# A change to a kernel

A Trainium2 kernel in Tile for eight cores. Each change is traced through the code before it is run; then its result is given, and at the end why.

## The inputs

From the reference program:

~~~python
kernel_name = 'mk_adj_resnorm_d1_adj_r2_6009de'
_drawn_inputs = setup_float32
def setup_float32(seed: int=0):
    np.random.seed(seed)
    _w = jnp.asarray
    def _rec_inputs():
        import jax
        import jax.numpy as jnp
        _gk = jax.random.key(0)
        x = -0.0005207 + 1.001 * jax.random.normal(jax.random.fold_in(_gk, 1), (3327, 128), jnp.float32)
        _a = jax.random.bernoulli(jax.random.fold_in(_gk, 2), 0.00240457, (3327, 3327))
        _a = jnp.logical_or(_a, jnp.eye(3327, dtype=bool))
        _af = _a.astype(jnp.float32)
        _af = _af * jax.random.uniform(jax.random.fold_in(_gk, 3), (3327, 3327), jnp.float32, 0.05, 1)
        adj = _af
        return (x, adj)
    x, adj = _rec_inputs()
    def _L0_gnn_setup():
        import jax, jax.numpy as jnp
        import numpy as np
        D_IN = 128
        D_ATTN = 64
        STEPS = 2
        TOP_P = 0.9
        TAU = 1.0
        LN_EPS = 1e-05
        N_NODES = 4096
        def _top_p_attention(X, W1, W2, W3):
            q = X @ W1.T @ W2.T
            k = X @ W3.T
            logits = q @ k.T / TAU
            probs = jax.nn.softmax(logits, axis=-1)
            idx = jnp.argsort(-probs, axis=-1)
            sp = jnp.take_along_axis(probs, idx, axis=-1)
            cs = jnp.cumsum(sp, axis=-1)
            keep_sorted = cs - sp < TOP_P
            rows = jnp.arange(probs.shape[0])[:, None]
            mask = jnp.zeros(probs.shape, dtype=bool).at[rows, idx].set(keep_sorted)
            A = probs * mask
            return A / jnp.maximum(A.sum(-1, keepdims=True), 1e-12)
        key = jax.random.key(0)
        ks = jax.random.split(key, 8)
        N, d, da, steps = (N_NODES, D_IN, D_ATTN, STEPS)
        X = jax.random.normal(ks[0], (N, d), dtype=jnp.float32)
        S = jax.random.uniform(ks[1], (N, N), dtype=jnp.float32)
        W1 = jax.random.normal(ks[2], (da, d), dtype=jnp.float32) / np.sqrt(d)
        W2 = jax.random.normal(ks[3], (da, da), dtype=jnp.float32) / np.sqrt(da)
        W3 = jax.random.normal(ks[4], (da, d), dtype=jnp.float32) / np.sqrt(d)
        U1 = jax.random.normal(ks[5], (steps, d, d), dtype=jnp.float32) / np.sqrt(d)
        U2 = jax.random.normal(ks[6], (steps, d, d), dtype=jnp.float32) / np.sqrt(d)
        ln_g = jnp.ones((d,), dtype=jnp.float32)
        ln_b = jnp.zeros((d,), dtype=jnp.float32)
        return {'X': X, 'S': S, 'W1': W1, 'W2': W2, 'W3': W3, 'U1': U1, 'U2': U2, 'ln_g': ln_g, 'ln_b': ln_b}
    _L0_gnn_all = _L0_gnn_setup()
    _L0_gnn_in = {k: v for k, v in _L0_gnn_all.items() if k in ('W1', 'W2', 'W3', 'U1', 'U2', 'ln_g', 'ln_b')}
    del _L0_gnn_all
    return {'x': x, 'adj': adj, 'L0_gnn_W1': _L0_gnn_in['W1'], 'L0_gnn_W2': _L0_gnn_in['W2'], 'L0_gnn_W3': _L0_gnn_in['W3'], 'L0_gnn_U1': _L0_gnn_in['U1'], 'L0_gnn_U2': _L0_gnn_in['U2'], 'L0_gnn_ln_g': _L0_gnn_in['ln_g'], 'L0_gnn_ln_b': _L0_gnn_in['ln_b']}
def setup_float32(seed=0):
    import zlib
    import numpy as np
    out = dict(_drawn_inputs(seed))
    spreads = {'L0_gnn_ln_g': (1.0, 0.2), 'L0_gnn_ln_b': (0.0, 0.1)}
    factors = {}
    for name, (base, spread) in spreads.items():
        noise = np.random.default_rng([zlib.crc32(name.encode()), seed]).standard_normal(out[name].shape)
        drawn = base * np.exp(spread * noise) if base else spread * noise
        out[name] = jnp.asarray(drawn.astype(out[name].dtype))
    for name, factor in factors.items():
        out[name] = (out[name] * factor).astype(out[name].dtype)
    return out
def setup_inputs():
    return {k: jnp.asarray(v).astype(jnp.bfloat16) for k, v in setup_float32(0).items()}
~~~

## The kernel

This version passes the check below. Parts that the changes do not touch are left out, as marked.

~~~python
from contextlib import ExitStack
import concourse.bass as bass
import concourse.tile as tile
from concourse import mybir
from concourse.masks import make_identity, make_upper_triangular
F32 = mybir.dt.float32
BF16 = mybir.dt.bfloat16
F16 = mybir.dt.float16
I32 = mybir.dt.int32
ALU = mybir.AluOpType
ACTF = mybir.ActivationFunctionType
AX = mybir.AxisListType
ENG = mybir.EngineType
N = 3327
R = 416
NP = 3328
CW = 208
BITS = 10
HBITS = 9
LOG_LO = -10.43
LOG_SPAN = 10.5
LO_VAL = 2.954e-05
SLACK = 0.0085
AUG = 256.0
HSCALE = 16384.0
LN_HSCALE = 9.704060527839234
GATHERS = ((), (0,), (1,), (), (3,), (4, 2), (), (6,), (7, 5), (), (9,), (10, 8), (11, 12))
FILL = [
    ((1, 2), (3, 4), (0,)),
    ((4, 3), (5, 6), (1, 2, 3)),
    ((5, 6), (7, 8), (4,)),
    ((7, 8), (9, 10), (5, 6)),
    ((9, 10), (11, 12), (8, 7)),
    ((12, 11), (), (9, 11, 10)),
    ((), (), (12,)),
]
DVE_MULT = (3, 8, 11)
BASES = [c * R for c in range(7)] + [N - R]
ITILES = [(384, 32), (0, 128), (128, 128), (256, 128)]
def input_shard_spec():
    return {}
def kernel(tc, ins, outs):
    nc = tc.nc
    x, adj = ins["x"], ins["adj"]
    W1, W2, W3 = ins["L0_gnn_W1"], ins["L0_gnn_W2"], ins["L0_gnn_W3"]
    U1, U2 = ins["L0_gnn_U1"], ins["L0_gnn_U2"]
    ln_g, ln_b = ins["L0_gnn_ln_g"], ins["L0_gnn_ln_b"]
    out = outs[0]
    with ExitStack() as st:
        cp = st.enter_context(tc.tile_pool(name="const", bufs=1))
        wk = st.enter_context(tc.tile_pool(name="work", bufs=5))
        sm = st.enter_context(tc.tile_pool(name="small", bufs=4))
        psA = st.enter_context(tc.tile_pool(name="psA", bufs=2, space=bass.MemoryType.PSUM))
        psH = st.enter_context(tc.tile_pool(name="psH", bufs=1, space=bass.MemoryType.PSUM))
        psB = st.enter_context(tc.tile_pool(name="psB", bufs=2, space=bass.MemoryType.PSUM))
        def ct(name, shape, dt=BF16):
            return cp.tile(shape, dt, name=name)
        def big():
            return psA.tile([128, 2, 512], F32, name="big")
        def hbig():
            return psH.tile([128, 2, 512], F32, name="hbig")
        def bank():
            return psB.tile([128, 512], F32, name="acc")
        def one(ap):
            return ap.rearrange("p (o r) -> p o r", o=1)
        why = "rank in 0..7 gives 0..2911"
        XT = ct("XT", [128, NP])
        W1s = ct("W1s", [64, 128])
        W2s = ct("W2s", [64, 64])
        W3s = ct("W3s", [64, 128])
        xo = ct("xo", [128, 4, 130])
        nc.scalar.dma_start(W3s[:], W3[:, :])
        nc.scalar.dma_start(W2s[:], W2[:, :])
        nc.scalar.dma_start(W1s[:], W1[:, :])
        nc.sync.dma_start_transpose(out=one(XT[:, 0:1248]), in_=x[0:1248, :])
        nc.sync.dma_start_transpose(out=one(XT[:, 1248:2912]), in_=x[1248:2912, :])
        nc.sync.dma_start_transpose(out=one(XT[:, 2912:NP]), in_=x[N - R:N, :])
        nc.scalar.preload_act_table_set("natural_log_exp_and_others")
        pida = nc.scalar.partition_id()
        basea = nc.s_assert_within(nc.scalar.snap(pida * R - (pida + 1) // 8), 0, N - R, skip_runtime_bounds_check_because=why)
        XO = ct("XO", [128, R])
        nc.scalar.dma_start_transpose(out=one(XO[:]), in_=x[bass.ds(basea, R), :])
        nc.scalar.dma_start(xo[:, 1:4, 0:128], x[bass.ds(basea, 384), :].rearrange("(s p) d -> p s d", p=128))
        nc.scalar.dma_start(xo[0:32, 0, 0:128], x[bass.ds(basea + 384, 32), :])
        pid = nc.sync.partition_id()
        base = nc.s_assert_within(nc.sync.snap(pid * R - (pid + 1) // 8), 0, N - R, skip_runtime_bounds_check_because=why)
        psched = ExitStack()
        psched.enter_context(tc.manual_schedule(engines={ENG.Pool}))
        kT = [ct("kT0", [128, 8, R], F16), ct("kT1", [128, 8, R], F16)]
        qT = [ct("qT0", [128, R], F16), ct("qT1", [128, R], F16)]
        kL = [ct("kL0", [128, 256], F16), ct("kL1", [128, 256], F16)]
        W3T = ct("W3T", [128, 128])
        nc.vector.memset(W3T[:, 64:128], 0.0)
        WqT = ct("WqT", [128, 128], F16)
        nc.vector.memset(WqT[:, 64:128], 0.0)
        negone = ct("negone", [128, 1], F32)
# ... lines 97 to 99 left out
        make_identity(nc, ident[:])
        kb = ct("kb", [128, 1], F32)
        nc.gpsimd.memset(kb[:], 0.0)
        nc.gpsimd.memset(kb[64:67, :], -wstep)
        nc.gpsimd.memset(kb[64:66, :], AUG)
        nc.gpsimd.memset(xo[32:64, 0, :], 0.0)
        nc.gpsimd.memset(xo[64:128, 0, :], 0.0)
        nc.gpsimd.memset(xo[:, :, 128:129], 1.0)
        nc.gpsimd.memset(xo[:, 1:4, 129:130], 0.0)
        nc.gpsimd.memset(xo[0:32, 0, 129:130], 0.0)
        identH = ct("identH", [128, 128], F16)
        nc.gpsimd.tensor_copy(identH[:], ident[:])
        identF = ct("identF", [128, 128], F32)
# ... lines 113 to 122 left out
        nc.gpsimd.memset(zz[:, 0], 1.0)
        qaug = [ct("qaug0", [128, 4, 67], F16), ct("qaug1", [128, 4, 67], F16)]
        zero1 = ct("zero1", [1, 512])
        nc.gpsimd.memset(zero1[:], 0.0)
# ... lines 127 to 130 left out
        def halves(dt=F32):
            return [psA.tile([128, 2, 512 if dt is F32 else 1024], dt, name="big") for _ in range(2)]
        def project(dst, w, src):
            pa, pb = halves()
            m = w.shape[1]
            nc.tensor.matmul(pa[0:m, 0, 0:256], w, src[:, 0:256], start=True, stop=True)
            nc.tensor.matmul(pb[0:m, 0, 0:R - 256], w, src[:, 256:R], start=True, stop=True)
            nc.vector.tensor_copy(dst[0:m, 0:256], pa[0:m, 0, 0:256])
            nc.scalar.copy(dst[0:m, 256:R], pb[0:m, 0, 0:R - 256])
        def transposed(rows, dst, evac=None):
            if evac is None:
                pa, pb = halves(BF16)
            else:
                pa = pb = psA.tile([128, 2, 1024], BF16, name="big")
            for i in (1, 2, 3, 0):
                o, m = ITILES[i]
                p, o2 = (pa, o) if pa is pb or o < 256 else (pb, o - 256)
                nc.tensor.transpose(p[:, 0, o2:o2 + m], rows(i), ident[0:m, 0:m])
            if evac is None:
                nc.vector.tensor_copy(dst[:, 0:256], pa[:, 0, 0:256])
                nc.scalar.copy(dst[:, 256:R], pb[:, 0, 0:R - 256])
            else:
                evac(dst[:, 0:R], pa[:, 0, 0:R])
        with tc.manual_schedule(engines={ENG.PE, ENG.DVE, ENG.Activation}):
            pw = psB.tile([128, 1024], BF16, name="acc")
            nc.tensor.transpose(pw[:, 64:128], W3s[:], ident[0:64, 0:64])
            nc.vector.tensor_copy(W3T[:, 0:64], pw[:, 64:128])
            pks = [big(), big(), hbig()]
            def kchunk(c):
                nc.tensor.matmul(pks[c // 2][:, c % 2, 0:R], W3T[:], XT[:, R * c:R * c + R], start=True, stop=True)
            for c in range(3):
                kchunk(c)
            nc.tensor.transpose(pw[0:64, 0:64], W2s[:], ident[0:64, 0:64])
            W2T = ct("W2T", [64, 64])
            nc.vector.tensor_copy(W2T[:], pw[0:64, 0:64])
            nc.vector.tensor_scalar(kT[0][:, 0:2, :], pks[0][:, :, 0:R], kb[:], None, op0=ALU.add)
            kchunk(3)
            pw2_ = bank()
            nc.tensor.matmul(pw2_[:, 0:64], W1s[:], W2T[:], start=True, stop=True)
            nc.scalar.copy(WqT[:, 0:64], pw2_[:, 0:64])
            nc.scalar.activation(kT[0][:, 2:4, :], pks[1][:, :, 0:R], ACTF.Identity, bias=kb[:])
            kchunk(4)
            kchunk(5)
            nc.vector.tensor_scalar(kT[0][:, 4:6, :], pks[2][:, :, 0:R], kb[:], None, op0=ALU.add)
            pq = bank()
            nc.tensor.matmul(pq[:, 0:R], WqT[:], XO[:], start=True, stop=True)
            nc.scalar.copy(qT[0][:], pq[:, 0:R])
            pks.append(big())
            kchunk(6)
            kchunk(7)
            nc.scalar.activation(kT[0][:, 6:8, :], pks[3][:, :, 0:R], ACTF.Identity, bias=kb[:])
        rT = ct("rT", [128, 25, R])
        rTl = ct("rTl", [128, 9, R])
        for c in range(8):
            b = BASES[c]
            nc.sync.dma_start_transpose(out=rT[:, 3 * c:3 * c + 3, :], in_=adj[bass.ds(base, R), b:b + 384])
            o = b + 384 - 32 * (c % 4)
            nc.sync.dma_start_transpose(out=rTl[:, c:c + 1, :], in_=adj[bass.ds(base, R), o:o + 128])
        U1T = ct("U1T", [128, 256])
        U2T = ct("U2T", [128, 256])
        nc.sync.dma_start_transpose(out=one(U1T[:]), in_=U1[:, :, :].rearrange("n a b -> (n a) b"))
        nc.sync.dma_start_transpose(out=one(U2T[:]), in_=U2[:, :, :].rearrange("n a b -> (n a) b"))
        xp = ct("xp", [128, 3, 128])
        nc.sync.dma_start(xp[:].rearrange("p s d -> p (s d)"), x[bass.ds(base, 384), :].rearrange("(p s) d -> p (s d)", s=3))
        gb = ct("gb", [128, 2, 128])
        nc.sync.dma_start(gb[:, 0, :], ln_g[:].rearrange("(o d) -> o d", o=1).broadcast_to([128, 128]))
        nc.sync.dma_start(gb[:, 1, :], ln_b[:].rearrange("(o d) -> o d", o=1).broadcast_to([128, 128]))
        iota1 = ct("iota1", [128, 2, 64], F16)
        nc.gpsimd.iota(iota1[:], pattern=[[0, 2], [1, 64]], base=1, channel_multiplier=0, allow_small_or_imprecise_dtypes=True)
        tri = ct("tri", [128, 128])
        make_upper_triangular(nc, tri[:], val=1.0, diag=False)
        onesB = ct("onesB", [128, 128])
        nc.gpsimd.memset(onesB[:], 1.0)
        onesH = ct("onesH", [64, 128], F16)
        nc.gpsimd.memset(onesH[:], 1.0)
        valid = ct("valid", [128, 4], F32)
# ... lines 207 to 217 left out
        J = ct("J", [128, 128], F16)
        nc.gpsimd.tensor_tensor(J[:, 0:64], identF[:, 0:64], identF[:, 64:128], op=ALU.add)
        nc.gpsimd.tensor_copy(J[:, 64:128], J[:, 0:64])
        nc.gpsimd.memset(qaug[0][32:64, 0, :], 0.0)
        for a in (kL[0][:], kL[1][:], kT[1][:].rearrange("p c l -> p (c l)")):
            nc.gpsimd.memset(a[64:128, :], 0.0)
            nc.gpsimd.memset(a[64:67, :], -wstep)
            nc.gpsimd.memset(a[64:66, :], AUG)
        ams = [ct(f"am{i}", [128, 2 * R], F16) for i in range(5)]
        nc.gpsimd.memset(rT[:, 24, :], 0.0)
        nc.gpsimd.memset(rTl[:, 8, :], 0.0)
# ... lines 229 to 233 left out
        nc.gpsimd.memset(payL[:, :, 129:130], 0.0)
        kTl = ct("kTl", [64, R], F16)
        XAT = [ct("XAT0", [128, 512]), ct("XAT1", [128, 512])]
        XFT = [ct("XFT0", [128, 512]), ct("XFT1", [128, 512])]
        for a in XAT + XFT:
            nc.gpsimd.memset(a[:, R:], 0.0)
        for c in range(7):
# ... lines 241 to 244 left out
        nc.gpsimd.dma_start(xg1[:, 22:24, 0:128], x[b + 128:b + 384, :].rearrange("(s p) d -> p s d", p=128))
        nc.gpsimd.dma_start(xg1[0:128, 24, 0:128], x[0:1664, :].rearrange("(c l) d -> c l d", l=R)[:, 384:416, :])
        nc.gpsimd.dma_start(xg1[0:96, 25, 0:128], x[1664:2912, :].rearrange("(c l) d -> c l d", l=R)[:, 384:416, :])
        nc.gpsimd.dma_start(xg1[96:128, 25, 0:128], x[N - 32:N, :])
        rest = [ct("rest0", [128, 8, 130]), ct("rest1", [128, 8, 130])]
        for a in rest:
            nc.gpsimd.memset(a[:], 0.0)
        for c in range(8):
            r = 32 * (c % 4)
            nc.gpsimd.tensor_copy(rest[0][r:r + 32, c, :], xg1[r:r + 32, 24 + c // 4, :])
        junkV = [ct(f"junkV{i}", [128, 128], BF16) for i in range(4)]
        junkA = ct("junkA", [128, 2, R], BF16)
        junkR = ct("junkR", [128, 4 * R], BF16)
        junkH = ct("junkH", [128, 4 * R], BF16)
        cexp = ct("cexp", [128, 4, 16, 8], F32)
        Eh = ct("Eh", [128, 4, R], F32)
        EhT = ct("EhT", [128, 26, 64], F16)
        amh = ct("amh", [128, 26, 64], F16)
        negm = ct("negm", [128, 4], F32)
        nbt = ct("nbt", [128, 4], F32)
        Tz = ct("Tz", [128, 4], F32)
        nbp = ct("nbp", [128, 4], F32)
        nbk = ct("nbk", [128, 4], F32)
        lof = ct("lof", [128, 4], F32)
        tcl = ct("tcl", [128, 4], F32)
        flag = ct("flag", [128, 4], F32)
        flagB = ct("flagB", [128, 4])
        keepf = ct("keepf", [128, 4], F32)
        rkf = ct("rkf", [128, 4], F16)
        cntI = ct("cntI", [1, 1], I32)
        brk = ct("brk", [128, 2, 4], F32)
        sc4 = ct("sc4", [128, 4, 4])
        diag = ct("diag", [128, 4, 128], F16)
        rscale = ct("rscale", [128, R], F32)
        zrow = [ct("zrow0", [1, 390]), ct("zrow1", [1, 390])]
        Pt = ct("Pt", [128, 4, 128], F16)
        PT = ct("PT", [64, 512], F16)
        nc.gpsimd.memset(PT[:, R:], 0.0)
        qhT = ct("qhT", [128, 64], F16)
        nc.gpsimd.memset(qhT[64:128, :], 0.0)
        thr = ct("thr", [128, 64], F16)
        xht = ct("xht", [128, 64])
        hrow = ct("hrow", [64, 128])
        groups = [list(range(8))]
        def slot_k(n, s, k=128):
            if s < 24:
                o = (s // 3) * R + 128 * (s % 3)
                return kT[n][:].rearrange("p c l -> p (c l)")[0:k, o:o + 128]
            return kL[n][0:k, 128 * (s - 24):128 * (s - 24) + 128]
        def logits(dst, rows, lhs, kc, c):
            last = c == 7
            nc.tensor.matmul(dst, lhs, kc, start=True, stop=not last)
            if last:
                nc.tensor.matmul(dst[:, 0:1], ones1[:, 0:rows], neg1[:], start=False, stop=True)
        def acc_tiles(zr, banks):
            accM, accL = banks
            for a in banks:
                nc.tensor.matmul(a[:, 0:260], zero1[:, 0:128], zr[:, 0:260], start=True, stop=False)
            return accM, accL, [accM[:, 0:130], accM[:, 130:260], accL[:, 0:130], accL[:, 130:260]]
        def dens(accs, floor):
            accM, accL = accs
            d = sm.tile([128, 4], F32, name="d")
            for h, a in enumerate(accs):
                nc.vector.tensor_scalar(d[:, 2 * h:2 * h + 2], a[:, 0:260].rearrange("p (t f) -> p t f", t=2)[:, :, 128], floor, None, op0=ALU.max)
            nc.vector.reciprocal(d[:], d[:])
            return d, [accM[0:32, 0:128], accM[:, 130:258], accL[:, 0:128], accL[:, 130:258]]
        def accumulate(acc, s, lhs, rhs):
            for i, (o, m) in enumerate(ITILES):
                nc.tensor.matmul(acc[i], lhs(o), rhs, start=False, stop=(s == 25 and i % 2 == 1))
        def diffuse(n, xs, rest, own):
            accM, accL, acc = acc_tiles(zrow[n], (bank(), bank()))
            for i, (o, m) in enumerate(ITILES):
                nc.tensor.matmul(acc[i], ident[0:m, :], own(i), start=False, stop=False)
            rf = rT[:].rearrange("p s l -> p (s l)")
            lf = rTl[:].rearrange("p s l -> p (s l)")
            for s in range(24):
                accumulate(acc, s, lambda o: rf[:, R * s + o:R * s + o + 128], xs(s))
            for c in range(8):
                for i, (o, m) in enumerate(ITILES):
                    nc.tensor.matmul(acc[i], lf[:, R * c + o:R * c + o + 128], rest[:, c, :], start=False, stop=(c == 7 and i % 2 == 1))
            return accM, accL
        def finishF(accs, pay, state=None, part=(0, 1, 2, 3)):
            if state is None or "dF" not in state:
                d, acc = dens(accs, 1e-30)
                if state is not None:
                    state["dF"] = (d, acc)
            else:
                d, acc = state["dF"]
            for i in part:
                m = ITILES[i][1]
                nc.scalar.activation(pay(i), acc[i], ACTF.Copy, scale=d[0:m, i:i + 1])
        def row_phase(n, xs, rest, own):
            kc, q = kT[n], qT[n]
            GA, GC = slice(0, 3), slice(3, 4)
            def mx(gs, k):
                nc.vector.tensor_reduce(out=negm[:, gs], in_=nmx[:, gs, :], op=ALU.min, axis=AX.X)
                dz = sm.tile([128, k, 4], F32, name=f"dz{k}")
                nc.vector.tensor_tensor(dz[:], negm[:, gs].unsqueeze(2).broadcast_to([128, k, 4]), nmx[:, gs, :], op=ALU.subtract)
                return dz
            def zsum(gs, k, dz):
                nc.vector.tensor_tensor(dz[:], dz[:], zz[:, gs, :], op=ALU.mult)
                zt = sm.tile([128, k], F32, name=f"zt{k}")
                nc.vector.tensor_reduce(out=zt[:], in_=dz[:], op=ALU.add, axis=AX.X)
                nc.vector.tensor_scalar(Tz[:, gs], zt[:], 0.9, None, op0=ALU.mult)
                return zt
            pis, fds = {}, {}
            bias = {2: negone}
            def setup(g0, k):
                pis[g0] = sm.tile([128, k], F32, name=f"pi{g0}")
                nc.gpsimd.tensor_scalar(pis[g0][:], negm[:, g0:g0 + k], -1.0, LOG_LO + LOG_SPAN / 2, op0=ALU.mult, op1=ALU.add)
            def aug(gs):
                nc.gpsimd.tensor_scalar(nbk[:, gs], negm[:, gs], 1.0 / wstep, -LOG_LO / wstep, op0=ALU.mult, op1=ALU.add)
                nc.gpsimd.tensor_scalar(nbp[:, gs], negm[:, gs], 1.0 / AUG, -LOG_LO / AUG, op0=ALU.mult, op1=ALU.add)
                nc.gpsimd.tensor_copy(qaug[n][:, gs, 64], nbp[:, gs])
                nc.gpsimd.tensor_tensor(qaug[n][:, gs, 65], nbp[:, gs], qaug[n][:, gs, 64], op=ALU.subtract)
            def probe(g0, k, fd=None):
                if fd is None:
                    fd = sm.tile([128, k], F32, name=f"fd{g0}")
                fds[g0] = fd
                for j in range(k):
                    t = g0 + j
                    nc.vector.scalar_tensor_tensor(
                        junkV[t][:], cand[:, t, :, :].rearrange("p c e -> p (c e)"), pis[g0][:, j:j + 1],
                        cexp[:, t, :, :].rearrange("p c e -> p (c e)"), op0=ALU.is_gt, op1=ALU.mult, accum_out=fd[:, j:j + 1])
            def step(g0, k, b):
# ... lines 370 to 372 left out
                np_ = sm.tile([128, k], F32, name=f"pi{g0}")
                if k == 1:
                    sg = sm.tile([128, 1], F32, name=f"sg{g0}")
                    nc.scalar.activation(sg[:], fds[g0][:], ACTF.Sign, bias=bias[g0][:])
                    nc.scalar.activation(np_[:], sg[:], ACTF.Identity, bias=pi[:], scale=w / 2)
                else:
                    pm = sm.tile([128, k], F32, name=f"pm{g0}")
                    nc.gpsimd.tensor_scalar(pm[:], pi[:], -(w if last else w / 2), None, op0=ALU.add)
                    bw = sm.tile([128, k], F32, name=f"bw{g0}")
# ... lines 382 to 386 left out
            with tc.manual_schedule(engines={ENG.PE, ENG.DVE, ENG.Activation}):
                pk4 = sm.tile([128, 34], F32, name="pk4")
                later = {}
                def finish(t, g, pl):
                    if t == 0:
                        nc.vector.tensor_reduce(out=pk4[:, 32:33], in_=pk4[:, 0:32], op=ALU.max, axis=AX.X, negate=True)
                        nc.scalar.activation(junkA[:], pl[:, :, 0:R], ACTF.Exp, bias=pk4[:, 32:33], scale=1.0, accum_out=pk4[:, 33:34])
                        return
                    nc.vector.tensor_reduce(out=nmx[:, t, g:g + 1], in_=cand[:, t, 4 * g:4 * g + 4, 0], op=ALU.max, axis=AX.X, negate=True)
                    nc.scalar.activation(junkA[:], pl[:, :, 0:R], ACTF.Exp, bias=nmx[:, t, g:g + 1], scale=1.0,
                                         accum_out=zz[:, t, g:g + 1])
                    if t == 1 and g == 3:
                        p3 = bank()
                        for j in range(4):
                            nc.tensor.matmul(p3[0:32, 34 * j:34 * j + 34], identF[:, 32 * j:32 * j + 32], pk4[:], start=True, stop=True)
                        p3v = p3[0:32, 0:136].rearrange("p (c e) -> p c e", c=4)
                        nc.scalar.copy(cand[0:32, 0, :, :].rearrange("p (c f) e -> p c (f e)", c=4), p3v[:, :, 0:32])
                        nc.scalar.copy(nmx[0:32, 0, :], p3v[:, :, 32])
                        nc.scalar.copy(zz[0:32, 0, :], p3v[:, :, 33])
                    elif t == 2 and g == 1:
                        pr_ = bank()
                        for i, (o, m) in enumerate(ITILES):
                            nc.tensor.matmul(pr_[0:m, 64 * i:64 * i + 64], q[0:64, o:o + m], identH[0:64, 0:64], start=True, stop=True)
                        nc.scalar.copy(qaug[n][:, 1:4, 0:64], pr_[:, 64:256].rearrange("p (t d) -> p t d", t=3))
                        nc.scalar.copy(qaug[n][0:32, 0, 0:64], pr_[0:32, 0:64])
                    elif t == 3 and g == 0:
                        later["dz"] = mx(GA, 3)
                        nc.scalar.activation(later["dz"][:], later["dz"][:], ACTF.Exp)
                        setup(0, 2)
                        setup(2, 1)
                        aug(GA)
                    elif t == 3 and g == 1:
                        zsum(GA, 3, later["dz"])
                        later["ln"] = sm.tile([128, 3], F32, name="lnT")
                        nc.scalar.activation(later["ln"][:], Tz[:, GA], ACTF.Ln)
                    elif t == 3 and g == 2:
                        nc.vector.tensor_tensor(nbt[:, GA], negm[:, GA], later["ln"][:], op=ALU.subtract)
                        for j in range(3):
                            nc.scalar.activation(cexp[:, j, :, :], cand[:, j, :, :], ACTF.Exp, bias=nbt[:, j:j + 1], scale=1.0)
# ... lines 426 to 449 left out
                for b in range(BITS):
                    if b + 1 == BITS:
                        w = LOG_SPAN / 2 ** BITS
                        fd2 = sm.tile([128, 2], F32, name="fd23")
                        pm2 = sm.tile([128, 2], F32, name="pm23")
                        bw2 = sm.tile([128, 2], F32, name="bw23")
# ... lines 456 to 470 left out
                    if b == 0:
                        zt = zsum(GC, 1, dzC)
                        bias[3] = sm.tile([128, 1], F32, name="nTz")
# ... lines 474 to 491 left out
        def ranks(pr):
            nc.tensor.matmul(pr[:, 0:4], tri[:], flagB[:], start=True, stop=False)
            for j in range(1, 4):
                nc.tensor.matmul(pr[:, j:4], onesB[:], flagB[:, 0:4 - j], start=False, stop=(j == 3))
            for j in range(4):
                nc.tensor.matmul(pr[:, 8:9], onesB[:], flagB[:, j:j + 1], start=(j == 0), stop=(j == 3))
            nc.scalar.activation(sc4[:, 0:2, :], brk[:], ACTF.Exp)
            nc.vector.tensor_copy(sc4[:, 2, :], Tz[:])
            nc.vector.scalar_tensor_tensor(rkf[:], pr[:, 0:4], 1.0, flagB[:], op0=ALU.add, op1=ALU.mult)
            nc.vector.tensor_tensor(sc4[:, 3, :], Tz[:], sc4[:, 2, :], op=ALU.subtract)
        def counts(pr):
            nc.vector.tensor_copy(cntI[:], pr[0:1, 8:9])
        class Scales:
            def __init__(self):
                self.fl = sm.tile([128, 4], F32, name="fl")
                self.es = sm.tile([128, 4], F32, name="es")
            def probes(self, ts):
                for t in ts:
                    nc.vector.scalar_tensor_tensor(
                        junkV[t][:], cand[:, t, :, :].rearrange("p c e -> p (c e)"), lof[:, t:t + 1],
                        cexp[:, t, :, :].rearrange("p c e -> p (c e)"), op0=ALU.is_gt, op1=ALU.mult, accum_out=self.fl[:, t:t + 1])
            def shift(self):
                sh = sm.tile([128, 4], F32, name="sh")
                nc.vector.tensor_tensor(sh[:], lof[:], negm[:], op=ALU.add)
                nc.vector.tensor_scalar(keepf[:], flagB[:], -1.0, HSCALE, op0=ALU.add, op1=ALU.mult)
                nc.scalar.activation(self.es[:], sh[:], ACTF.Exp)
            def total(self):
                nc.vector.tensor_tensor(self.fl[:, 0:3], self.fl[:, 0:3], Tz[:, 0:3], op=ALU.mult)
            def floor(self):
                nc.vector.tensor_scalar(self.fl[:], self.fl[:], 1e-12, -1.0, op0=ALU.max, op1=ALU.mult)
            def invert(self):
                nc.vector.reciprocal(self.fl[:], self.fl[:])
            def keep(self):
                nc.vector.tensor_tensor(self.es[:], self.es[:], keepf[:], op=ALU.mult)
            def finish(self):
                nc.vector.tensor_tensor(self.fl[:], self.fl[:], self.es[:], op=ALU.mult)
            def diagonals(self, pool):
                for t, (o, m) in enumerate(ITILES):
                    if pool:
                        nc.gpsimd.tensor_scalar(diag[:, t, :], identH[:], self.fl[:, t:t + 1], None, op0=ALU.mult)
                    else:
                        nc.scalar.activation(diag[:, t, :], identH[:], ACTF.Copy, scale=self.fl[:, t:t + 1])
            def spread(self, ps):
                for t, (o, m) in enumerate(ITILES):
                    nc.tensor.matmul(ps[:, o:o + m], onesB[0:m, :], diag[0:m, t, 0:m], start=True, stop=True)
                nc.scalar.activation(rscale[:], ps[:, 0:R], ACTF.Copy, scale=1.0 / HSCALE)
        def main_pass(n, xs, alloc_acc):
            state, tiles = {}, {}
            def front(sp, alloc=big):
                pl = alloc()
                for h in range(2):
                    nc.tensor.matmul(pl[:, h, 0:R], slot_k(n, 2 * sp + h), qT[n][:], start=True, stop=True)
                ep = wk.tile([128, 2 * R], F16, name="ep")
                nc.scalar.activation(ep[:].rearrange("p (h l) -> p h l", h=2), pl[:, :, 0:R], ACTF.Exp)
                tiles[sp] = ep
            def compare(sp):
                mk = wk.tile([128, 2 * R], F16, name="mk")
                nc.vector.tensor_scalar(mk[:], tiles[sp][:], 1.0, None, op0=ALU.is_ge)
                tiles[sp] = (tiles[sp], mk)
            def mask(sp, eng=nc.vector):
                if not isinstance(tiles[sp], tuple):
                    compare(sp)
                ep, mk = tiles[sp]
                am = ams[sp % 5]
                eng.tensor_tensor(am[:, 0:2 * R], ep[:], mk[:], op=ALU.mult)
            def gather(sp):
                if sp == 0:
                    state["acc"] = alloc_acc()
                am = ams[sp % 5]
                for h in range(2):
                    t = 2 * sp + h
                    nc.tensor.matmul(state["acc"][:, 0:R], xs(t)[:, 0:128], am[:, R * h:R * h + R], start=(t == 0), stop=(t == 25))
            return state, front, compare, mask, gather
        def hard_rows(n, xs, proj, fill, ph=None):
# ... lines 566 to 569 left out
            for t, (o, m) in enumerate(ITILES):
                nc.tensor.matmul(ph[0:66, 1, 0:64], qaug[n][0:m, t, 0:66], Pt[0:m, t, 0:64], start=(t == 0), stop=(t == 3))
            for t, (o, m) in enumerate(ITILES):
                nc.tensor.matmul(ph[:, 0, 0:4], Pt[0:m, t, :], sc4[0:m, :, t], start=(t == 0), stop=(t == 3))
            nc.vector.tensor_copy(qhT[0:66, :], ph[0:66, 1, 0:64])
            br = sm.tile([128, 2], F32, name="br")
            nc.vector.tensor_scalar(br[:], ph[:, 0, 0:2], LO_VAL, None, op0=ALU.max)
            for g in range(2):
                pe_ = big()
                for h in range(2):
                    for hh in range(2):
                        c = 4 * hh + 2 * g + h
                        logits(pe_[64 * hh:64 * hh + 64, h, 0:R], 64, qhT[:], kT[n][:, c, :], c)
                nc.scalar.activation(Eh[:, 2 * g:2 * g + 2, :], pe_[:, :, 0:R], ACTF.Exp, bias=lnh[:, 0:1])
            th = sm.tile([128, 1], F32, name="th")
            nc.vector.tensor_copy(th[:], ph[:, 0, 3:4])
            nc.vector.tensor_tensor(th[:], th[:], ph[:, 0, 2:3], op=ALU.add)
            code = sm.tile([128, 2], F32, name="code")
            nc.vector.tensor_copy(code[:], br[:].bitcast(I32))
            Wt = sm.tile([128, HBITS + 1], F32, name="Wt")
            nc.vector.tensor_tensor(Wt[:, HBITS:HBITS + 1], code[:, 1:2], code[:, 0:1], op=ALU.subtract)
            nc.vector.tensor_scalar(Wt[:, 0:HBITS], pw2[:], Wt[:, HBITS:HBITS + 1], None, op0=ALU.mult)
            pi = sm.tile([128, 1], I32, name="pih")
            nc.vector.tensor_tensor(pi[:], code[:, 0:1], Wt[:, 0:1], op=ALU.add)
            fill(-1)
            ef = Eh[:].rearrange("p c l -> p (c l)")
            for k in range(HBITS):
                fd = sm.tile([128, 1], F16, name="fdh")
                nc.vector.scalar_tensor_tensor(junkH[:], ef, pi[:].bitcast(F32), ef, op0=ALU.is_gt, op1=ALU.mult, accum_out=fd[:])
                nc.tensor.matmul(ph[:, 0, 16 + k:17 + k], J[:], fd[:], start=True, stop=True)
                pm = sm.tile([128, 1], F32, name="pmh")
                last = k + 1 == HBITS
                nc.vector.tensor_tensor(pm[:], pi[:], Wt[:, (k if last else k + 1):(k + 1 if last else k + 2)], op=ALU.subtract)
                fill(k)
                if k == 4:
                    pT = psA.tile([128, 2, 1024], F16, name="big")
                    for t, (o, m) in enumerate(ITILES):
                        nc.tensor.transpose(pT[0:64, 0, o:o + m], Pt[0:m, t, 0:64], identH[0:m, 0:m])
                    nc.scalar.copy(PT[:, 0:R], pT[0:64, 0, 0:R])
                if k in (5, 6):
                    s0, s1 = (0, 16) if k == 5 else (16, 26)
                    pe_ = big()
                    pf = pe_[:].rearrange("p a b -> p (a b)")
                    for s in range(s0, s1):
                        nc.tensor.matmul(pf[:, 64 * (s - s0):64 * (s - s0) + 64], slot_k(n, s), qhT[:], start=True, stop=True)
                    nc.scalar.activation(EhT[:, s0:s1, :], pf[:, 0:64 * (s1 - s0)].rearrange("p (s r) -> p s r", r=64), ACTF.Exp, bias=lnh[:, 1:2])
                bw = sm.tile([128, 1], F32, name="bwh")
                nc.vector.tensor_scalar(bw[:], ph[:, 0, 16 + k:17 + k], th[:], Wt[:, k:k + 1], op0=ALU.is_ge, op1=ALU.mult)
                pi = sm.tile([128, 1], I32, name="pih")
                nc.vector.tensor_tensor(pi[:], bw[:], pm[:], op=ALU.add)
            npi = sm.tile([128, 1], F32, name="npi")
            ra = sm.tile([128, 1], F32, name="ra")
            sa = sm.tile([128, 1], F32, name="sa")
            nc.scalar.activation(npi[:], pi[:].bitcast(F32), ACTF.Copy, scale=-1.0)
            nc.scalar.activation(junkR[:], ef, ACTF.Relu, bias=npi[:], accum_out=ra[:])
            nc.scalar.activation(junkR[:], ef, ACTF.Sign, bias=npi[:], accum_out=sa[:])
            dg = sm.tile([64, 64], F16, name="dg")
            nc.vector.tensor_scalar(dg[:], identF[0:64, 0:64], pi[0:64].bitcast(F32), HSCALE, op0=ALU.mult, op1=ALU.mult)
            nc.tensor.matmul(ph[:, 1, 64:128], onesH[:], dg[:], start=True, stop=True)
            nc.vector.tensor_copy(thr[:], ph[:, 1, 64:128])
            pieces = ((0, 7, nc.vector), (7, 14, nc.vector), (14, 20, nc.vector), (20, 26, nc.gpsimd))
            for s0, s1, eng in pieces[3:] + pieces[:3]:
                nc.vector.tensor_tensor(amh[:, s0:s1, :], EhT[:, s0:s1, :], thr[:].unsqueeze(1).broadcast_to([128, s1 - s0, 64]), op=ALU.is_ge)
                eng.tensor_tensor(amh[:, s0:s1, :], amh[:, s0:s1, :], EhT[:, s0:s1, :], op=ALU.mult)
            first, final = pieces[0][0], pieces[2][1] - 1
            def weighted(p):
                for s in range(pieces[p][0], pieces[p][1]):
                    nc.tensor.matmul(ph[:, 1, 128:192], xs(s)[:, 0:128], amh[:, s, :], start=(s == first), stop=(s == final))
            for p in (0, 3, 1, 2):
                weighted(p)
            ks = sm.tile([128, 1], F16, name="ks")
            nc.vector.tensor_scalar(sa[:], sa[:], 4.0 * R, 0.5, op0=ALU.add, op1=ALU.mult)
            nc.vector.scalar_tensor_tensor(ks[:], sa[:], pi[:].bitcast(F32), ra[:], op0=ALU.mult, op1=ALU.add)
            nc.vector.tensor_copy(xht[:], ph[:, 1, 128:192])
            nc.tensor.matmul(ph[:, 0, 32:33], J[:], ks[:], start=True, stop=True)
            nc.tensor.matmul(ph[0:64, 1, 192:320], xht[:], proj, start=True, stop=True)
            d = sm.tile([64, 1], F32, name="dh")
            nc.vector.tensor_scalar(d[:], ph[0:64, 0, 32:33], HSCALE, 1e-12, op0=ALU.mult, op1=ALU.max)
            nc.vector.reciprocal(d[:], d[:])
            nc.vector.tensor_scalar(hrow[:], ph[0:64, 1, 192:320], d[:], None, op0=ALU.mult)
        def perm(t, s):
            return t[:, s:s + 382:3] if s < 3 else t[:, 384:512]
        def count():
            return nc.values_load(cntI[0:1, 0:1], min_val=0, max_val=R, skip_runtime_bounds_check_because="a count of 416 flags")
        def pay(w):
            return lambda i: (payM[:, w, i - 1, 0:128] if i else payL[:, w, 0:128])
        def nothing(k=0):
            pass
        def xs1(s):
            return xg1[:, s, :]
        nc.gpsimd.tensor_copy(kL[0][0:64, :].rearrange("p (c l) -> p c l", c=8), kT[0][0:64, :, 384:416])
        facc, last_pool = row_phase(0, xs1, rest[0], lambda i: xo[0:ITILES[i][1], i, :])
        with tc.manual_schedule(engines={ENG.DVE, ENG.PE, ENG.Activation}):
            mstate, front, compare, mask, gather = main_pass(0, xs1, bank)
            sc = Scales()
            sc.shift()
            sc.probes(range(4))
            sc.total()
            front(0)
            pr = hbig()[:, 0, :]
            ranks(pr)
            sc.floor()
            counts(pr)
            sc.keep()
            sc.invert()
            front(1)
            compare(0)
            sc.finish()
            fstate = {}
            finishF(facc, pay(1), fstate, (0, 1))
            front(2, hbig)
            for sp in range(13):
                if sp < 10:
                    front(sp + 3, hbig if sp % 3 == 2 else big)
                if sp < 12:
                    compare(sp + 1)
                mask(sp, nc.gpsimd if sp in (2, 5, 8) else nc.vector)
                for t in GATHERS[sp]:
                    gather(t)
                if sp == 2:
                    finishF(facc, pay(1), fstate, (2, 3))
                elif sp == 5:
                    sc.diagonals(True)
                elif sp == 10:
                    sc.spread(bank())
            nc.vector.tensor_tensor(XAT[0][:, 0:R], mstate["acc"][:, 0:R], rscale[:], op=ALU.mult)
        cnt = count()
# ... lines 697 to 705 left out
        p = psA.tile([128, 2, 1024], BF16, name="big")
# ... lines 707 to 713 left out
        with tc.issue_after(last_pool.ins):
            with tc.collective(replica_groups=groups, shared_outs=[kT[1][0:64], gM[:], gL[:]], sems=3) as cc:
# ... lines 716 to 718 left out
                cc.remote_dma_broadcast_einops(gL[:], payL[:].rearrange("p w f -> p (w f)"), remote_sem=s2, repeat="R p f -> S p R f")
                cc.wait_inc(s0, 16, acquire=[kT[1][0:64]])
                cc.wait_inc(s1, 16, acquire=[gM[:]])
                cc.wait_inc(s2, 16, acquire=[gL[:]])
# ... lines 723 to 725 left out
        psched.close()
        nc.gpsimd.tensor_copy(kL[1][0:64, :].rearrange("p (c l) -> p c l", c=8), kT[1][0:64, :, 384:416])
        xl2 = ct("xl2", [128, 2, 130])
        for c in range(8):
# ... lines 730 to 736 left out
        def xs2(w):
            def f(s):
                if s < 24:
                    o = 390 * w + 130 * (s % 3)
                    return gM[:, s // 3, o:o + 130]
                return xl2[:, s - 24, :]
            return f
        rowsF = ct("rowsF", [128, 4, 128])
        def rF(i):
            return rowsF[0:ITILES[i][1], i, :]
        facc, _ = row_phase(1, xs2(1), rest[1], lambda i: payM[:, 1, i - 1, :] if i else payL[:, 1, :])
        sched = ExitStack()
        sched.enter_context(tc.manual_schedule(engines={ENG.DVE, ENG.PE, ENG.Activation}))
        ph = hbig()
        pr = ph[:, 0, 480:512]
        ranks(pr)
        sc = Scales()
        mstate, front, compare, mask, gather = main_pass(1, xs2(0), bank)
        zs = [None, None]
        state = {}
        def zterms(h, terms):
            for a, u in terms:
                for j in range(2):
                    s = 2 * h + j
                    lhs = (xp[:, s, :] if s < 3 else xo[:, 0, 0:128]) if a is None else perm(a, s)
                    nc.tensor.matmul(zs[h][:, 128 * j:128 * j + 128], ident[:] if a is None else lhs, lhs if a is None else u, start=False, stop=False)
        Z0 = [(None, None), (XFT[0], U1T[:, 0:128]), (XAT[0], U2T[:, 0:128]), (XFT[1], U1T[:, 128:256])]
        Z1 = [(XAT[1], U2T[:, 128:256])]
        def fill(k):
            if k == -2:
                front(0)
            elif k == -1:
                compare(0)
                mask(0, nc.gpsimd)
                counts(pr)
                sc.shift()
                sc.probes((0, 1, 2, 3))
                front(1)
                front(2)
            elif k < 7:
                masks, fronts, gathers = FILL[k]
                if k == 0:
                    sc.total()
                    sc.floor()
                    finishF(facc, rF)
                for sp in masks:
                    if sp == 1:
                        sc.invert()
                    mask(sp, nc.vector if sp in DVE_MULT else nc.gpsimd)
                    if sp == 1:
                        sc.keep()
                    elif sp == 2:
                        sc.finish()
                for i in range(max(len(fronts), len(gathers))):
                    for sp in gathers[i:i + 1]:
                        gather(sp)
                    for sp in fronts[i:i + 1]:
                        front(sp)
                if k == 0:
                    cnts.append(count())
                if k == 1:
                    sc.diagonals(False)
                elif k == 2:
                    transposed(rF, XFT[1], nc.scalar.copy)
                elif k == 3:
                    sc.spread(big()[:, 0, :])
                    transposed(pay(1), XFT[0], nc.scalar.copy)
            elif k == 7:
                nc.vector.tensor_tensor(XAT[1][:, 0:R], mstate["acc"][:, 0:R], rscale[:], op=ALU.mult)
                for h in range(2):
                    zs[h] = bank()
                    nc.tensor.matmul(zs[h][:, 0:256], zero1[:, 0:128], zero1[:, 0:256], start=True, stop=False)
                    zterms(h, Z0)
            elif k == 8:
                zterms(0, Z1)
                zterms(1, Z1)
        cnts = []
        hard_rows(1, xs2(0), U2T[:, 128:256], fill, ph)
        cnt = cnts[0]
        for s in range(4):
            nc.tensor.matmul(zs[s // 2][:, 128 * (s % 2):128 * (s % 2) + 128], perm(PT, s), hrow[:], start=False, stop=(s % 2 == 1))
        sched.close()
        with tc.If(cnt > 64):
            with tc.For_i(0, 6, 1):
                nc.vector.tensor_scalar(rkf[:], rkf[:], -64.0, None, op0=ALU.add)
                hard_rows(1, xs2(0), U2T[:, 128:256], nothing)
                for s in range(4):
                    nc.tensor.matmul(zs[s // 2][:, 128 * (s % 2):128 * (s % 2) + 128], perm(PT, s), hrow[:], start=False, stop=True, skip_group_check=True)
        tln = ct("tln", [128, 4, 128], F32)
        wln = ct("wln", [128, 4, 128], F16)
        y = ct("y", [128, 4, 128])
        def hz(i):
            return zs[i // 2][:, 128 * (i % 2):128 * (i % 2) + 128]
        def wz(i):
            return wln[:, i, :]
        def moments(src, i, mv):
            bst = sm.tile([128, 6], F32, name="bst")
            nc.vector.bn_stats(bst[:], src(i))
            return lambda: nc.vector.bn_aggr(mv[:, i, :], bst[:])
        def inverse(mv, rs, a, b):
            nc.scalar.activation(rs[:, a:b], mv[:, a:b, 1], ACTF.Ln, bias=epsT[:], scale=1.0)
            nc.scalar.activation(rs[:, a:b], rs[:, a:b], ACTF.Exp, scale=-0.5)
        def centre(i):
            nc.vector.scalar_tensor_tensor(tln[:, i, :], hz(i), mv1[:, i, 0:1], gb[:, 0, :], op0=ALU.subtract, op1=ALU.mult)
        def residual(i):
            nc.vector.scalar_tensor_tensor(wln[:, i, :], tln[:, i, :], rs1[:, i:i + 1], xb[:, i, :], op0=ALU.mult, op1=ALU.add)
        def normal(i):
            nc.vector.tensor_scalar(y[:, i, :], wln[:, i, :], mv2[:, i, 0:1], rs2[:, i:i + 1], op0=ALU.subtract, op1=ALU.mult)
        mv1, mv2 = ct("mv1", [128, 4, 2], F32), ct("mv2", [128, 4, 2], F32)
        rs1, rs2 = ct("rs1", [128, 4], F32), ct("rs2", [128, 4], F32)
        with tc.manual_schedule(engines={ENG.DVE, ENG.Activation}):
# ... lines 848 to 872 left out
            nmr = sm.tile([128, 1], F32, name="nmr")
# ... lines 874 to 890 left out
        def rows_view(c0, c1, a):
            v = out[R * c0:R * c1, :].rearrange("(c l) d -> c l d", l=R)[:, 0:384, :]
            return v.rearrange("c (p s) d -> p c (s d)", s=3)[a]
# ... lines 894 to 902 left out
~~~

## The check

Each version is built for the chip and then run in the instruction-level simulator with its race detector on. The run must end, and the outputs must be finite and agree with the reference within bounds. A version can fail by a data race, a semaphore race, a deadlock, NaN or inf, wrong values, a read of memory that it has not written, or a refusal by the build. The simulator fills memory that was never written with NaN and refuses most reads of bytes that still belong to an earlier tile. Tile gives a tile its slot at its first write; tiles of one tag take their slots in the order in which the code first writes them, while other ready work may be reordered; a deadlock over slots is found when the kernel is built.

## Change 1, to the kernel above

~~~diff
--- before.py
+++ after.py
@@ -27,14 +27,14 @@
 GATHERS = ((), (0,), (1,), (), (3,), (4, 2), (), (6,), (7, 5), (), (9,), (10, 8), (11, 12))
 FILL = [
     ((1, 2), (3, 4), (0,)),
-    ((4, 3), (5, 6), (1, 2, 3)),
-    ((5, 6), (7, 8), (4,)),
+    ((3, 4), (5, 6), (1, 2)),
+    ((5, 6), (7, 8), (3, 4)),
     ((7, 8), (9, 10), (5, 6)),
-    ((9, 10), (11, 12), (8, 7)),
-    ((12, 11), (), (9, 11, 10)),
+    ((9, 10), (11, 12), (7, 8)),
+    ((11, 12), (), (9,)),
+    ((), (), (10, 11)),
     ((), (), (12,)),
 ]
-DVE_MULT = (3, 8, 11)
 BASES = [c * R for c in range(7)] + [N - R]
 ITILES = [(384, 32), (0, 128), (128, 128), (256, 128)]
 def input_shard_spec():
@@ -79,7 +79,7 @@
         pida = nc.scalar.partition_id()
         basea = nc.s_assert_within(nc.scalar.snap(pida * R - (pida + 1) // 8), 0, N - R, skip_runtime_bounds_check_because=why)
         XO = ct("XO", [128, R])
-        nc.scalar.dma_start_transpose(out=one(XO[:]), in_=x[bass.ds(basea, R), :])
+        owna = nc.s_assert_within(nc.scalar.snap(pida * R), 0, NP - R, skip_runtime_bounds_check_because="rank in 0..7 gives 0..2912")
         nc.scalar.dma_start(xo[:, 1:4, 0:128], x[bass.ds(basea, 384), :].rearrange("(s p) d -> p s d", p=128))
         nc.scalar.dma_start(xo[0:32, 0, 0:128], x[bass.ds(basea + 384, 32), :])
         pid = nc.sync.partition_id()
@@ -158,23 +158,25 @@
             pks = [big(), big(), hbig()]
             def kchunk(c):
                 nc.tensor.matmul(pks[c // 2][:, c % 2, 0:R], W3T[:], XT[:, R * c:R * c + R], start=True, stop=True)
-            for c in range(3):
-                kchunk(c)
+            kchunk(0)
+            kchunk(1)
+            nc.vector.tensor_scalar(kT[0][:, 0:2, :], pks[0][:, :, 0:R], kb[:], None, op0=ALU.add)
+            kchunk(2)
             nc.tensor.transpose(pw[0:64, 0:64], W2s[:], ident[0:64, 0:64])
             W2T = ct("W2T", [64, 64])
-            nc.vector.tensor_copy(W2T[:], pw[0:64, 0:64])
-            nc.vector.tensor_scalar(kT[0][:, 0:2, :], pks[0][:, :, 0:R], kb[:], None, op0=ALU.add)
+            nc.scalar.copy(W2T[:], pw[0:64, 0:64])
             kchunk(3)
             pw2_ = bank()
             nc.tensor.matmul(pw2_[:, 0:64], W1s[:], W2T[:], start=True, stop=True)
             nc.scalar.copy(WqT[:, 0:64], pw2_[:, 0:64])
+            nc.scalar.copy(XO[:], XT[:, bass.ds(owna, R)])
             nc.scalar.activation(kT[0][:, 2:4, :], pks[1][:, :, 0:R], ACTF.Identity, bias=kb[:])
             kchunk(4)
             kchunk(5)
-            nc.vector.tensor_scalar(kT[0][:, 4:6, :], pks[2][:, :, 0:R], kb[:], None, op0=ALU.add)
             pq = bank()
             nc.tensor.matmul(pq[:, 0:R], WqT[:], XO[:], start=True, stop=True)
-            nc.scalar.copy(qT[0][:], pq[:, 0:R])
+            nc.vector.tensor_copy(qT[0][:], pq[:, 0:R])
+            nc.vector.tensor_scalar(kT[0][:, 4:6, :], pks[2][:, :, 0:R], kb[:], None, op0=ALU.add)
             pks.append(big())
             kchunk(6)
             kchunk(7)
@@ -254,7 +256,6 @@
             nc.gpsimd.tensor_copy(rest[0][r:r + 32, c, :], xg1[r:r + 32, 24 + c // 4, :])
         junkV = [ct(f"junkV{i}", [128, 128], BF16) for i in range(4)]
         junkA = ct("junkA", [128, 2, R], BF16)
-        junkR = ct("junkR", [128, 4 * R], BF16)
         junkH = ct("junkH", [128, 4 * R], BF16)
         cexp = ct("cexp", [128, 4, 16, 8], F32)
         Eh = ct("Eh", [128, 4, R], F32)
@@ -617,17 +618,11 @@
                 nc.vector.tensor_scalar(bw[:], ph[:, 0, 16 + k:17 + k], th[:], Wt[:, k:k + 1], op0=ALU.is_ge, op1=ALU.mult)
                 pi = sm.tile([128, 1], I32, name="pih")
                 nc.vector.tensor_tensor(pi[:], bw[:], pm[:], op=ALU.add)
-            npi = sm.tile([128, 1], F32, name="npi")
-            ra = sm.tile([128, 1], F32, name="ra")
-            sa = sm.tile([128, 1], F32, name="sa")
-            nc.scalar.activation(npi[:], pi[:].bitcast(F32), ACTF.Copy, scale=-1.0)
-            nc.scalar.activation(junkR[:], ef, ACTF.Relu, bias=npi[:], accum_out=ra[:])
-            nc.scalar.activation(junkR[:], ef, ACTF.Sign, bias=npi[:], accum_out=sa[:])
             dg = sm.tile([64, 64], F16, name="dg")
             nc.vector.tensor_scalar(dg[:], identF[0:64, 0:64], pi[0:64].bitcast(F32), HSCALE, op0=ALU.mult, op1=ALU.mult)
             nc.tensor.matmul(ph[:, 1, 64:128], onesH[:], dg[:], start=True, stop=True)
             nc.vector.tensor_copy(thr[:], ph[:, 1, 64:128])
-            pieces = ((0, 7, nc.vector), (7, 14, nc.vector), (14, 20, nc.vector), (20, 26, nc.gpsimd))
+            pieces = ((0, 7, nc.vector), (7, 13, nc.vector), (13, 18, nc.vector), (18, 26, nc.gpsimd))
             for s0, s1, eng in pieces[3:] + pieces[:3]:
                 nc.vector.tensor_tensor(amh[:, s0:s1, :], EhT[:, s0:s1, :], thr[:].unsqueeze(1).broadcast_to([128, s1 - s0, 64]), op=ALU.is_ge)
                 eng.tensor_tensor(amh[:, s0:s1, :], amh[:, s0:s1, :], EhT[:, s0:s1, :], op=ALU.mult)
@@ -635,16 +630,16 @@
             def weighted(p):
                 for s in range(pieces[p][0], pieces[p][1]):
                     nc.tensor.matmul(ph[:, 1, 128:192], xs(s)[:, 0:128], amh[:, s, :], start=(s == first), stop=(s == final))
+            def sums(p):
+                for s in range(pieces[p][0], pieces[p][1]):
+                    nc.tensor.matmul(ph[0:64, 0, 32:33], amh[:, s, :], xs(s)[:, 128:129], start=(s == first), stop=(s == final))
             for p in (0, 3, 1, 2):
                 weighted(p)
-            ks = sm.tile([128, 1], F16, name="ks")
-            nc.vector.tensor_scalar(sa[:], sa[:], 4.0 * R, 0.5, op0=ALU.add, op1=ALU.mult)
-            nc.vector.scalar_tensor_tensor(ks[:], sa[:], pi[:].bitcast(F32), ra[:], op0=ALU.mult, op1=ALU.add)
+                sums(p)
             nc.vector.tensor_copy(xht[:], ph[:, 1, 128:192])
-            nc.tensor.matmul(ph[:, 0, 32:33], J[:], ks[:], start=True, stop=True)
             nc.tensor.matmul(ph[0:64, 1, 192:320], xht[:], proj, start=True, stop=True)
             d = sm.tile([64, 1], F32, name="dh")
-            nc.vector.tensor_scalar(d[:], ph[0:64, 0, 32:33], HSCALE, 1e-12, op0=ALU.mult, op1=ALU.max)
+            nc.vector.tensor_scalar(d[:], ph[0:64, 0, 32:33], 1e-12, None, op0=ALU.max)
             nc.vector.reciprocal(d[:], d[:])
             nc.vector.tensor_scalar(hrow[:], ph[0:64, 1, 192:320], d[:], None, op0=ALU.mult)
         def perm(t, s):
@@ -773,35 +768,32 @@
                 sc.probes((0, 1, 2, 3))
                 front(1)
                 front(2)
-            elif k < 7:
+            elif k < 8:
                 masks, fronts, gathers = FILL[k]
-                if k == 0:
-                    sc.total()
-                    sc.floor()
+                steps = {0: (sc.total, sc.floor), 1: (sc.invert, sc.keep)}.get(k, ())
+                for i in range(2):
+                    for f in steps[i:i + 1]:
+                        f()
+                    for sp in masks[i:i + 1]:
+                        mask(sp, nc.gpsimd)
+                if k == 1:
+                    sc.finish()
                     finishF(facc, rF)
-                for sp in masks:
-                    if sp == 1:
-                        sc.invert()
-                    mask(sp, nc.vector if sp in DVE_MULT else nc.gpsimd)
-                    if sp == 1:
-                        sc.keep()
-                    elif sp == 2:
-                        sc.finish()
-                for i in range(max(len(fronts), len(gathers))):
+                for i in range(2):
                     for sp in gathers[i:i + 1]:
                         gather(sp)
                     for sp in fronts[i:i + 1]:
                         front(sp)
                 if k == 0:
                     cnts.append(count())
-                if k == 1:
+                elif k == 2:
                     sc.diagonals(False)
-                elif k == 2:
                     transposed(rF, XFT[1], nc.scalar.copy)
                 elif k == 3:
+                    transposed(pay(1), XFT[0], nc.scalar.copy)
+                elif k == 4:
                     sc.spread(big()[:, 0, :])
-                    transposed(pay(1), XFT[0], nc.scalar.copy)
-            elif k == 7:
+            if k == 7:
                 nc.vector.tensor_tensor(XAT[1][:, 0:R], mstate["acc"][:, 0:R], rscale[:], op=ALU.mult)
                 for h in range(2):
                     zs[h] = bank()
~~~

### Trace

1. The diff, in order.
   - `FILL` grows to eight entries in ascending order and `DVE_MULT` goes.
   - The DMA transpose into `XO` goes. A register `owna = pida * R` replaces it, and `nc.scalar.copy(XO[:], XT[:, bass.ds(owna, R)])` is added.
   - In the projection, `kT[0][:, 0:2]` moves before `kchunk(2)`, the `W2T` copy moves to ScalarE, and the `qT[0]` copy moves to VectorE ahead of `kT[0][:, 4:6]`.
   - `junkR`, `npi`, `ra`, `sa` and `ks` go. `sums(p)` accumulates into `ph[0:64, 0, 32:33]`, and `pieces` becomes 0-7, 7-13, 13-18, 18-26.
   - `fill` uses `FILL` up to k = 7. `finishF(facc, rF)` moves from the head of k = 0 to k = 1 after the masks. The diagonals, transposes and spread shift by about one k.

2. `XO`. Who writes those columns, and are they the right rows? Three sync transposes fill `XT`: columns 0-1247, 1248-2911, and 2912-3327 from `x[N - R:N]`, which is rows 2911-3326. For rank 0 `owna` = 0, giving rows 0-415. For rank 3 it is 1248. For rank 7 it is 2912, giving rows 2911-3326, equal to the old `basea` = 2911. The end is 2912 + 416 = 3328 = `NP`. ScalarE reads and writes SBUF in bf16 at 2-byte steps, which is legal. The values are the same.

3. Projection slots. `big` has two slots: `pks[0]` and `pks[1]`. `pks[3]` needs `pks[0]` released by the VectorE `kT[0][:, 0:2]`, which depends only on chunks 0 and 1. `acc` has two slots: `pw`, `pw2_`, then `pq` on the slot of `pw`, whose last reader is the ScalarE `W2T` copy. That copy needs only the second transpose. PE reaches `pq` after `pw2_`, which itself needed `W2T`. `qT[0]` waits on `pq`, which waits on `WqT` and `XO`, both earlier on ScalarE. No cycle here.

4. `sums`. Bank 0 of `ph` takes `ph[0:64, 0, 32:33]` while `weighted` accumulates in bank 1 (`ph[:, 1, 128:192]`). Do the two open groups clear each other? The Trainium skill's PSUM page says that a `first_mm` clears bits of one 2 KiB bank on the written quadrants. Banks 0 and 1 are separate, and the other bank-0 results are complete and only read. Order 0, 3, 1, 2 starts at s = 0 and stops at s = 17, each tile once: 7 + 8 + 6 + 5 = 26. Column 128 of `xs` is the column that `dens` takes as the row sum. `thr` carries `HSCALE` and is compared directly with `EhT`, so `amh` is on that scale in both numerator and sum, and dropping the `HSCALE` factor is consistent.

5. `ams` reuse, five buffers, mask before gather in code order.
   - k = -1 masks 0; k = 0 masks 1, 2 and gathers 0; k = 1 masks 3, 4 and gathers 1, 2.
   - k = 2 masks 5, 6 into buffers 0, 1, whose gathers are already issued.
   - k = 4 masks 9, 10 into 4, 0 after gathers 4 and 5.
   - k = 5 masks 11, 12 into 1, 2 after gathers 6 and 7. k = 6 gathers 10, 11; k = 7 gathers 12, then reads the result.

   Start falls on t = 0 and stop on t = 25. No buffer is overwritten early.

6. `Scales`: total, floor at k = 0; invert, keep, finish at k = 1; diagonals at k = 2; spread at k = 4; `rscale` used at k = 7. The order holds.

7. The moved `finishF(facc, rF)`. Who holds the `acc` slots when `gather(0)` runs? `psB` has `bufs=2`. `diffuse` takes `acc_tiles(zrow[n], (bank(), bank()))`, so `accM` and `accL` occupy both. The call inside `row_phase` is left out, but `dens` unpacks exactly `accM, accL = accs`. PSUM has no other room: `psA` 2 x 2 banks, `psH` 2, `psB` 2, which is all 8.

8. `gather(0)` runs `state["acc"] = alloc_acc()`, which is `bank`, and writes it at once. It needs one slot of `accM` or `accL`, whose last readers are the `dens` operations and ScalarE copies of `finishF`. Before the change these stood at the head of k = 0, before `gather(0)`. Now they stand in k = 1. In phase 0 the first half, `finishF(facc, pay(1), fstate, (0, 1))`, likewise precedes `gather(0)` and frees `accM`, which agrees with this count of slots.

9. Is late release alone harmless? Could VectorE reach `dens` while PE waits? `sched` fixes PE, DVE and Activation to code order.
   - PE at k = 0: `gather(0)`, `front(3)`, then `front(4)`; at k = 1 the `J` matmul into column 17.
   - VectorE: k = 0 `bw`, `pi`, the k = 1 probe and `pm`, then `fill(1)`: `invert`, `compare(3)`, `keep`, `compare(4)`, `finish`, and only then `dens`.

   `compare(3)` reads `tiles[3]`, the `ep` of `front(3)`. ScalarE makes it from matmuls that sit behind `gather(0)` on PE.

10. The ring therefore closes: `gather(0)` waits for a slot of `acc`; that waits for `dens` in k = 1; on VectorE that stands behind `compare(3)`; that needs `front(3)`; on PE that stands behind `gather(0)`. Could PE pass `gather(0)`? The manual schedule covers PE, so no. Could GpSimd free it? Its masks do not touch PSUM.

11. Weighing: steps 2 to 6 show no fault in the printed lines. Step 10 is certain on every schedule, since all three engines are in fixed order and only two `acc` slots exist. The forecast is a slot deadlock, found when the kernel is built. The remaining uncertainty is the unprinted part of `row_phase`, which would have to obtain `facc` other than through `diffuse`.

Verdict before the run: it deadlocks (chance of passing: 4 in 100).

### Result

The version deadlocked.

~~~text
concourse.bass_interp.DeadlockException: Deadlock detected!
Tile acc_2026 (needed by I-2027, InstMatmult from kernel.py::564) is waiting for a slot of tag 'acc' (without tag= or offset=, a tile's tag is its name) of pool 'psB' (bufs=2); all of that tag's slots are held by acc_1598, acc_1599.
If the tiles on a line above must be live at the same time, raise bufs= for their tag or give some of them another tag.
Core 0, ins I-2028, InstMatmult from kernel.py::564 deadlocked waiting for instruction I-2027, InstMatmult from kernel.py::564 to start in instruction I-2028
Core 0, ins I-2030, InstMatmult from kernel.py::544 deadlocked waiting for instruction I-2028, InstMatmult from kernel.py::564 to start in instruction I-2030
Core 0, ins I-2031, InstMatmult from kernel.py::544 deadlocked waiting for instruction I-2030, InstMatmult from kernel.py::544 to start in instruction I-2031
Core 0, ins I-2033, InstActivation from kernel.py::546 deadlocked waiting for instruction I-2031, InstMatmult from kernel.py::544 to complete in instruction I-2033
Core 0, ins I-2033, InstActivation from kernel.py::546 deadlocked waiting for instruction I-2030, InstMatmult from kernel.py::544 to complete in instruction I-2033
Core 0, ins I-2035, InstMatmult from kernel.py::544 deadlocked waiting for instruction I-2030, InstMatmult from kernel.py::544 to start in instruction I-2035
Core 0, ins I-2038, InstActivation from kernel.py::546 deadlocked waiting for instruction I-2036, InstMatmult from /
~~~

## Trying a fix

Steps 7 to 10 found it. acc_1598 and acc_1599 are accM and accL; acc_2026 is the tile of gather(0), needed by I-2027. I-2030 and I-2031, queued behind it, are front(3), and I-2033 its Exp. The repair puts finishF(facc, rF) before gather(0).

~~~diff
--- before.py
+++ after.py
@@ -777,7 +777,8 @@
                     for sp in masks[i:i + 1]:
                         mask(sp, nc.gpsimd)
-                if k == 1:
+                if k == 0:
+                    finishF(facc, rF)
+                elif k == 1:
                     sc.finish()
-                    finishF(facc, rF)
                 for i in range(2):
                     for sp in gathers[i:i + 1]:
~~~

At k = 0 the only compares that VectorE meets before dens are compare(1) and compare(2), and fronts 1 and 2 are already issued on PE. The copies then release both acc slots before gather(0). One slot serves the gathers; at k = 7 zs takes the other and then that one, after XAT[1] is read. The remaining risk is the new sums, whose column 128 of xs2(0) is likely filled in left-out lines. Chance of passing: 88 in 100.

The patched version passed the check.

The run confirms that `finishF(facc, rF)` ahead of `gather(0)` lifts the deadlock; the patched version was not run on a chip. The patch cures the fault and gives up only the later place of `finishF`. That acc_1598 and acc_1599 are `accM` and `accL` rests on the left-out call in `row_phase`, though the try says it flatly. The pass found no fault in column 128 of `xs2(0)`. The try's "after XAT[1] is read" is inexact: the slot is free once the VectorE multiply that writes `XAT[1]` has read `mstate["acc"]`; `XAT[1]` itself is read only at k = 8.

## Why change 1 failed

Deciding rule, from the check's text, the code and the message: a tile gets its slot at its first write, and engines under `manual_schedule` do not pass an instruction. The first kernel was protected by calling `finishF(facc, rF)` at the head of `k == 0`, ahead of `gather(0)` and of every compare that needs a front queued behind it.

On a chip. The build stops while the instructions are being ordered, so no program exists and nothing reaches a chip.

The trace in hindsight. The forecast was right, by the true cause. Steps 7 to 10 decided it. The message confirms the holders' count and the PE chain; it does not print the VectorE end in the part shown.

Step 1 is false in "The diagonals, transposes and spread shift by about one k": the diagonals go from 1 to 2 and the spread from 3 to 4, but the transposes stay at 2 and 3.

Step 7 rested on the left-out call in `row_phase`; the two named holders, numbered in a row as that pair would be, and the passing repair bear it out. No second fault showed. The patched version retains the `XO` copy and `sums`, and a simulator pass found no fault there.

To carry over. When a release of accumulator slots is moved later in a hand-ordered schedule, count the slots of that tag at the next first write, then check whether the engine that must release them stands behind work queued after that write.
